# A change to a kernel

A Trainium2 kernel in raw Bass. Each change is traced through the code before it is run; then its result is given, and at the end why.

## The inputs

From the reference program:

~~~python
kernel_name = 'mk_macaron_d1_jaxref_r4_5ff95c'
~~~

The reference program's inputs, by name, type and shape:

~~~text
L0_attn_x: float32 [4, 2048, 256]
L0_attn_W_q: float32 [256, 256]
L0_attn_W_k: float32 [256, 256]
L0_attn_W_v: float32 [256, 256]
L0_attn_W_g: float32 [256, 256]
L0_attn_W_o: float32 [256, 256]
L0_attn_log_decay: float32 [256]
L0_ffn_norm_g: float32 [256]
L0_ffn_norm_b: float32 [256]
L0_ffn_slot_g: float32 [256]
L0_ffn_slot_b: float32 [256]
L0_ffn_scale: float32 [1]
L0_ffn_slot_embeds: float32 [16, 64, 256]
L0_ffn_Wg: float32 [16, 256, 512]
L0_ffn_bg: float32 [16, 512]
L0_ffn_Wu: float32 [16, 256, 512]
L0_ffn_bu: float32 [16, 512]
L0_ffn_Wd: float32 [16, 512, 256]
L0_ffn_bd: float32 [16, 256]
~~~

## The kernel

This version passes the check below. Parts that the changes do not touch are left out, as marked.

~~~python
import math
from collections import namedtuple
from contextlib import ExitStack
import concourse.bass as bass
from concourse import mybir
F32 = mybir.dt.float32
F32R = mybir.dt.float32r
ALU = mybir.AluOpType
ACT = mybir.ActivationFunctionType
AX_X = mybir.AxisListType.X
P = 128
B, T, D = 4, 2048, 256
E, S, F = 16, 64, 512
CHUNK = 32
EPS = 1e-5
KD = D // P
KF = F // P
SL = E * S
NSC = SL // P
GT = 4
GN = GT * P
NG = T // GN
BANK = 512
HB = SL // BANK
DMA = 16
AT_SLOTS = 34624
AT_ROW_MAX = AT_SLOTS + 4 * KD * SL * B
AT_LOGITS = AT_ROW_MAX + 4 * B * NG * GT
AT_EXP = AT_LOGITS + 4 * NG * NSC * GN
AT_PARTS = AT_EXP + 4 * NSC * GN + 28672
AT_SMALL = AT_PARTS + 32768
# ... lines 32 to 36 left out
    def sb(self, name, shape, dt=F32):
        return self.ctx.enter_context(self.nc.sbuf_tensor(self.tag + name, shape, dt))
    def ps(self, name, shape):
        return self.ctx.enter_context(self.nc.psum_tensor(self.tag + name, shape, F32))
    def sem(self, name):
        self.named[name] = self.nc.alloc_semaphore(self.tag + name)
        self.sems.append(self.named[name])
        return self.named[name]
# ... lines 45 to 48 left out
class Stage:
    def __init__(self, al, tag):
        self.al, self.tag, self.named = al, tag, {}
    def sb(self, name, shape, offset, dt=F32):
        return self.al.nc.alloc_sbuf_tensor_at(self.al.tag + self.tag + name, shape, dt, offset=offset)
    def row(self, offset, *tensors):
        made = []
        for name, shape, dt in tensors:
            made.append(self.sb(name, shape, offset, dt))
            offset += -(-4 * math.prod(shape[1:]) // 32) * 32
        return made
    def sem(self, name):
        self.named[name] = self.al.sem(self.tag + name)
        return self.named[name]
    def __getitem__(self, name):
        return self.named[name]
def rd(ap):
    return ap.bitcast(F32)
def dve_wait(dve, c, sem, value):
    dve.wait_ge(sem, value)
    dve.memset(c["dve_carrier"][:, :], 0.0)
# ... lines 70 to 110 stand in the diff
            pool.memset(c["minus_half"][:, :], -0.5).then_inc(const_done, 1)
            pool.memset(c["ident"][:, :], 0.0).then_inc(ident_zero, 1)
            pool.wait_ge(ident_zero, 1)
            pool.affine_select(out=c["ident"][:, :], in_=c["ident"][:, :], compare_op=ALU.not_equal, fill=1.0,
                               base=0, pattern=[[-1, P]], channel_multiplier=1).then_inc(const_done, 1)
            pool.wait_ge(mv_done, NSC)
            pool.tensor_scalar(var_eps[:, :], mv[:, :, 1], 1.0, EPS, ALU.mult, ALU.add).then_inc(var_done, 1)
# ... lines 118 to 204 stand in the diff
    xn_stored = [al.sem(f"xn_stored{i}") for i in range(2)]
    xback_loaded = [al.sem(f"xback_loaded{i}") for i in range(2)]
    lt_stored = [al.sem(f"lt_stored{g}") for g in range(NG)]
    stats_done, mv_done, var_done, rstd_done = (al.sem(n) for n in ("stats_done", "mv_done", "var_done", "rstd_done"))
    xn_by_act, minus_done, offset_done = al.sem("xn_by_act"), al.sem("minus_done"), al.sem("offset_done")
    xn_done, chunk_max, row_tr, row_max_done = (al.sem(n) for n in ("xn_done", "chunk_max", "row_tr", "row_max_done"))
    scaled, slots_done, last_slots_done = al.sem("scaled"), al.sem("slots_done"), al.sem("last_slots_done")
    xT_tr, xT_hi_done = al.sem("xT_tr"), al.sem("xT_hi_done")
    lo_by_dve, lo_by_pool = al.sem("lo_by_dve"), al.sem("lo_by_pool")
# ... lines 214 to 216 left out
    xs_hi_done, xs_done, dispatched, first_half = (al.sem(n) for n in ("xs_hi_done", "xs_done", "dispatched", "first_half"))
    tsum_done, inv_done, inv_stored, inv_loaded = (al.sem(n) for n in ("tsum_done", "inv_done", "inv_stored", "inv_loaded"))
    LAST = B * NG - 1
    HALF = NSC // 2
# ... lines 221 to 252 left out
    def sp_program(sp):
        x_g = x_in.rearrange("b (g p t) d -> (b g) p t d", g=NG, t=GT)
        def load_x(i, par):
            sp.dma_start(xin[par][:, :, :], x_g[i]).then_inc(x_loaded[par], DMA)
        def store_xn(i, par, b, g):
            wait_normalized(sp, i, b, g)
            sp.dma_start(xn_dram[i], xin[par][:, :, :]).then_inc(xn_stored[par], DMA)
        def load_back(i, par):
# ... lines 261 to 269 stand in the diff
        store_xn(1, 1, 0, 1)
        def emit(b, fill, drain):
# ... lines 272 to 306 left out
    def pool_program(pool):
        def norm_scale(i, par):
            pool_wait(pool, c, mv_done, GT * (i + 1))
            pool.tensor_scalar(var_eps[par][:, :], mv[par][:, :, 1], 1.0 + EPS, EPS * EPS,
                               ALU.mult, ALU.add).then_inc(var_done, 1)
            pool.wait_ge(var_done, i + 1)
            pool.tensor_tensor(rstd[par][:, :], var_eps[par][:, :], c["minus_half"][:, 0:GT],
                               ALU.pow).then_inc(rstd_done, 1)
# ... lines 315 to 327 left out
        def slot_shift(b, k, h):
            half = slots[:, k, h * (E // HB):(h + 1) * (E // HB), b - 1, :]
            pool.wait_ge(scaled, 3 + KD * HB * (b - 1) + KD * h + k + 1)
            pool.tensor_tensor(half, half, c["shift"][:, k:k + 1].unsqueeze(2).to_broadcast([P, E // HB, S]),
                               ALU.add).then_inc(slots_done, 1)
        def transposed_lo(i, par):
            for k in range(KD):
# ... lines 335 to 342 stand in the diff
            for g in range(NG):
                i = b * NG + g
# ... lines 345 to 366 left out
                if drain and fill and g == NG - 1:
                    for h in range(HB):
                        for k in range(KD):
                            slot_shift(b, k, h)
        batches(pool, emit)
    def dve_program(dve):
# ... lines 373 to 380 stand in the diff
            for t in range(GT):
                dve.bn_aggr(mv[par][:, t, :], stats[par][:, t, :]).then_inc(mv_done, 1)
        def transposed_lo(i, par, k):
            dve.wait_ge(xT_hi_done, KD * i + k + 1)
            dve.tensor_tensor(xT_lo[par][:, k, :], ps_t[k][:, :], rd(xT_hi[par][:, k, :]),
                              ALU.subtract).then_inc(lo_by_dve, 1)
# ... lines 387 to 403 left out
        def negative_max(b, i, j, h, drain):
# ... lines 405 to 407 left out
            half = slice(h * HALF, (h + 1) * HALF)
# ... lines 409 to 414 left out
        def exp_lo(j, t, h):
            n = HB * (GT * j + t) + h
            dve.wait_ge(e_hi_done, n + 1)
            dve.tensor_tensor(e_lo[t % 2][:, h * BANK:(h + 1) * BANK], ps_t[h][:, :],
                              rd(e_hi[t % 2][:, h * BANK:(h + 1) * BANK]), ALU.subtract).then_inc(e_lo_done, 1)
        def normalize(i):
            dve.wait_ge(rstd_done, i + 1)
            dve.wait_ge(mv_done, GT * (i + 1))
            for t in range(GT):
# ... lines 424 to 435 stand in the diff
            dve.wait_ge(tsum_done, 1 + b)
            dve.reciprocal(inv[:, :], tsum[:, :]).then_inc(inv_done, 1)
# ... lines 438 to 523 left out
    def act_program(act):
        def transposed_hi(i, par, k, keep):
            act.wait_ge(xT_tr, KD * i + k + 1)
            if keep:
                act.activation(xT[:, k, :], ps_t[k][:, :], ACT.Copy)
            act.activation(xT_hi[par][:, k, :], ps_t[k][:, :], ACT.Copy).then_inc(xT_hi_done, 1)
        def normalize(b, g, par, tiles=range(GT)):
            if exists(b, g, 2) and act_normalizes(b, g):
                for t in tiles:
                    if t == 0:
                        act.wait_ge(offset_done, by_act(b, g))
                    last = act.activation(xin[par][:, t, :], xin[par][:, t, :], ACT.Identity, bias=offset[par][:, t:t + 1],
                                          scale=rstd[par][:, t:t + 1])
                if t == GT - 1:
                    last.then_inc(xn_by_act, 1)
        def logits_out(b, g, i, sc, drain):
# ... lines 540 to 543 left out
            act.activation(lt[:, g, sc, :], ps_l[sc % 2][:, :], ACT.Identity,
                           bias=c["slot_shift"][:, sc:sc + 1]).then_inc(logit_out, 1)
        def exponentials(g, fill, chunks):
# ... lines 547 to 554 stand in the diff
                j = i - NG
                def evict(*chunks):
                    if fill:
                        for sc in chunks:
                            logits_out(b, g, i, sc, drain)
# ... lines 560 to 583 left out
                elif drain and fill:
# ... lines 585 to 588 left out
                    evict(0)
                    tokens_hi()
                    evict(1, 2)
# ... lines 592 to 599 stand in the diff
                        tokens_hi(0)
                        evict(4)
                        tokens_hi(1)
                    evict(*range(4 if g == 0 else 5, NSC - 2))
# ... lines 604 to 645 left out
    def pe_program(pe):
        def transpose_tokens(i, par, b, g):
            wait_normalized(pe, i, b, g)
            for k in range(KD):
                for t in range(GT):
                    mm = pe.transpose(ps_t[k][:, t * P:(t + 1) * P], xin[par][:, t, k * P:(k + 1) * P],
                                      c["ident"][:, :])
                mm.then_inc(xT_tr, 1)
# ... lines 654 to 676 left out
        def dispatch_half(b, g, j, t, h):
            start = g == 0 and t == 0
            stop = g == NG - 1 and t == GT - 1
            half = slice(h * BANK, (h + 1) * BANK)
# ... lines 681 to 692 left out
        def dispatch(b, g, j, t):
            pe.wait_ge(xs_done, 1 + GT * j + t + 1)
            for h in range(HB):
                dispatch_half(b, g, j, t, h)
# ... lines 697 to 703 stand in the diff
                j = i - NG
                begin = isinstance(b, int) and b == 0 and g == 0
                mm = (lambda sc: logits(b, g, i, g % 2, sc, begin)) if fill else (lambda sc: None)
                nxt = fill and exists(b, g, 1)
                late = fill and not begin and (not drain or g == 0)
                mm(0)
                if late:
                    if not drain:
                        mm(1)
                    transpose_row_max(i - 1, ps_t[0])
# ... lines 714 to 728 stand in the diff
                        mm(3)
                    if nxt and pool_makes_lo(b, g):
                        pe.wait_ge(xT_hi_done, KD * (i + 2))
                    elif nxt:
# ... lines 733 to 739 left out
                    if g > 0:
                        mm(3)
# ... lines 742 to 748 stand in the diff
                    if drain and not fill and g == 0 and t == 0:
                        pe.wait_ge(xs_done, 1 + GT * j + 1)
# ... lines 751 to 795 left out
    hi = {"g": (gu0[0], gu1[0]), "u": (gu0[1], gu1[1]), "d": (dn[0], dn[2])}
    lo = {"g": (gu0[2], gu1[2]), "u": (gu0[3], gu1[3]), "d": (dn[1], dn[3])}
# ... lines 798 to 807 left out
        al.sem(n) for n in ("max_hi_done", "max_lo_done", "max_tr", "max_out", "max_stored"))
# ... lines 809 to 1032 left out
def combine_stage(nc, c, al, banks, experts, x_in, x_out, logits_dram, max_rows_dram, eout):
# ... lines 1034 to 1049 left out
    xin, xout = (xin0, xin1), (xout0, xout1)
# ... lines 1051 to 1056 left out
    rows_loaded = [al.sem(f"rows_loaded{i}") for i in range(2)]
    x_loaded = [al.sem(f"x_loaded{i}") for i in range(2)]
    stored = [al.sem(f"stored{i}") for i in range(2)]
# ... lines 1060 to 1076 left out
        half = slice(h * NSC // 2, (h + 1) * NSC // 2)
# ... lines 1078 to 1105 left out
        x_g = x_in.rearrange("b (g p t) d -> (b g) p t d", g=NG, t=GT)
        y_g = x_out.rearrange("b (g p t) d -> (b g) p t d", g=NG, t=GT)
        def load_x(n, par):
            sp.dma_start(xin[par][:, :, :], x_g[n]).then_inc(x_loaded[par], DMA)
# ... lines 1110 to 1247 left out
    def pe_program(pe):
# ... lines 1249 to 1296 left out
                        mm = by_lo(i, bpar, t, sc)
                    mm.then_inc(mixed, 1)
# ... lines 1299 to 1309 stand in the diff
        steps, mask = al.sb("steps", [P, P]), al.sb("mask", [P, P])
# ... lines 1311 to 1317 stand in the diff
        qT, v = al.sb("qT", [P, KD, GN]), al.sb("v", [P, GT, D])
        gate = [al.sb(f"gate{i}", [P, KD, GN]) for i in range(2)]
        sc = al.sb("sc", [P, GT, P])
        o, o_hi, o_lo = al.sb("o", [P, KD, GN]), al.sb("o_hi", [P, KD, GN], F32R), al.sb("o_lo", [P, KD, GN], F32R)
        stats, mv = al.sb("stats", [P, GT, 6]), [al.sb(f"mv{i}", [P, GT, 2]) for i in range(2)]
        var_eps, rstd = al.sb("var_eps", [P, GT]), [al.sb(f"rstd{i}", [P, GT]) for i in range(2)]
        ps = [al.ps(f"ps{i}", [P, BANK]) for i in range(8)]
        ps_t, ps_q, ps_v, ps_g = ps[0:2], ps[2:4], ps[4:6], ps[6:8]
        def weights_block():
            with ExitStack() as wctx:
                wa = Scope(nc, wctx, tag + "w_")
                loaded, w_tr, hi_done, lo_done = (wa.sem(n) for n in ("loaded", "w_tr", "hi_done", "lo_done"))
                z_step, a_step, steps_done, mask_done = (wa.sem(n) for n in ("z_step", "a_step", "steps_done", "mask_done"))
                block = wctx.enter_context(nc.Block())
                jobs = [(n, k) for n in "mvgo" for k in range(KD)]
                @block.sync
                def _(sp):
                    for n in "qkvgo":
                        sp.dma_start(w_raw[n][:, :, :], prm["W_" + n].rearrange("(k p) d -> p k d", p=P)).then_inc(loaded, DMA)
                    sp.dma_start(ld[:, :], prm["log_decay"][0:1].rearrange("(a n) -> a n", a=1).to_broadcast([P, 1]))                      .then_inc(loaded, DMA)
# ... lines 1338 to 1377 left out
                def _(pe):
                    pe.wait_ge(loaded, 6 * DMA)
                    for n, (w, k) in enumerate(jobs):
                        cols = slice(k * P, (k + 1) * P)
                        for j in range(KD):
                            if w == "m":
                                mm = pe.matmul(ps[n][:, 0:D], w_raw["q"][:, j, cols], w_raw["k"][:, j, :],
                                               start=j == 0, stop=j == KD - 1)
                            else:
                                mm = pe.transpose(ps[n][:, j * P:(j + 1) * P], w_raw[w][:, j, cols], c["ident"][:, :])
# ... lines 1388 to 1400 stand in the diff
            emit(1, 1, True, 2)
            with eng.Fori(1, NGR // 2 - 1) as pair:
                for q in range(2):
                    emit(2 * pair + q, q, True, 2)
            emit(NGR - 2, 0, True, 1)
            emit(NGR - 1, 1, True, 0)
        @block.sync
        def _(sp):
            x_g = x_in.rearrange("b (g t p) d -> (b g) p t d", g=NG, t=GT)
            y_g = x_out.rearrange("b (g t p) d -> (b g) p t d", g=NG, t=GT)
            for n in range(2):
                sp.dma_start(xin[n][:, :, :], x_g[n]).then_inc(x_loaded[n], DMA)
            def emit(g, q, before, ahead):
                if ahead == 2:
                    sp.wait_ge(base_done, g + 1)
                    sp.dma_start(xin[q][:, :, :], x_g[g + 2]).then_inc(x_loaded[q], DMA)
                if before:
# ... lines 1418 to 1427 stand in the diff
                pool_wait(pool, c, mv_done, GT * (g + 1))
                pool.tensor_scalar(var_eps[:, :], mv[q][:, :, 1], 1.0, EPS, ALU.mult, ALU.add).then_inc(var_done, 1)
                pool.wait_ge(var_done, g + 1)
                pool.tensor_tensor(rstd[q][:, :], var_eps[:, :], c["minus_half"][:, 0:GT], ALU.pow).then_inc(rstd_done, 1)
            def residual(g, q, first):
# ... lines 1433 to 1435 left out
                pool.tensor_tensor(base[q][:, :, :], xin[q][:, :, :], xn[q][:, :, :], ALU.add).then_inc(base_done, 1)
            norm_scale(0, 0)
            residual(0, 0, True)
            def emit(g, q, before, ahead):
                if ahead >= 1:
# ... lines 1441 to 1446 stand in the diff
                dve.wait_ge(x_loaded[q], DMA * (g // 2 + 1))
                for t in range(GT):
                    dve.bn_stats(stats[:, t, :], xin[q][:, t, :]).then_inc(stats_done, 1)
                dve_wait(dve, c, stats_done, GT * (g + 1))
                for t in range(GT):
                    dve.bn_aggr(mv[q][:, t, :], stats[:, t, :]).then_inc(mv_done, 1)
            def normalize(g, q, first):
                dve.wait_ge(rstd_done, g + 1)
                dve.wait_ge(mv_done, GT * (g + 1))
                if not first:
                    dve.wait_ge(xT_tr, KD * (g - 1))
                    dve.wait_ge(base_done, g - 1)
                for t in range(GT):
                    last = dve.tensor_scalar(xn[q][:, t, :], xin[q][:, t, :], mv[q][:, t, 0:1],
                                             rstd[q][:, t:t + 1], ALU.subtract, ALU.mult)
                last.then_inc(xn_done, 1)
# ... lines 1463 to 1490 left out
            token_stats(0, 0)
            normalize(0, 0, True)
            tokens_lo(0, 0)
            def emit(g, q, before, ahead):
                if ahead >= 1:
# ... lines 1496 to 1512 stand in the diff
            def tokens_hi(g, q):
                for k in range(KD):
                    act.wait_ge(xT_tr, KD * g + k + 1)
                    act.activation(xT[q][:, k, :], ps_t[k][:, :], ACT.Copy).then_inc(xT_out, 1)
# ... lines 1517 to 1524 left out
            def emit(g, q, before, ahead):
# ... lines 1526 to 1533 left out
                if ahead >= 1:
                    tokens_hi(g + 1, 1 - q)
                for h in range(KD):
                    act.wait_ge(v_mm, KD * g + h + 1)
# ... lines 1538 to 1543 stand in the diff
            def three(out, a_hi, a_lo, b_hi, b_lo, start, stop):
                pe.matmul(out, a_hi, b_hi, start=start, stop=False)
                pe.matmul(out, a_hi, b_lo, start=False, stop=False)
                return pe.matmul(out, a_lo, b_hi, start=False, stop=stop)
            def transpose_tokens(g, q):
                pe.wait_ge(xn_done, g + 1)
                for k in range(KD):
                    for t in range(GT):
                        mm = pe.transpose(ps_t[k][:, t * P:(t + 1) * P], xn[q][:, t, k * P:(k + 1) * P], c["ident"][:, :])
                    mm.then_inc(xT_tr, 1)
# ... lines 1554 to 1577 left out
            def emit(g, q, before, ahead):
# ... lines 1579 to 1602 left out
                for t in range(GT):
                    cols = slice(t * P, (t + 1) * P)
                    for k in range(KD):
                        mm = pe.matmul(ps_g[0][:, cols], xT[q][:, k, cols], qT[:, k, cols],
# ... lines 1607 to 1619 stand in the diff
        route, experts, combine = Stage(al, "r_"), Stage(al, "e_"), Stage(al, "c_")
        slots = route.sb("slots", [P, KD, E, B, S], AT_SLOTS)
        neg_row_max = route.sb("neg_row_max", [P, B, NG, GT], AT_ROW_MAX)
        eout = experts.sb("eout", [P, B, NSC, D], AT_LOGITS)
        first_group, c_programs = combine_stage(nc, c, combine, banks, experts, x_in, x_out, scratch["logits"],
# ... lines 1625 to 1631 stand in the diff
        def _(sp):
            r_programs[0](sp)
# ... lines 1634 to 1655 left out
def macaron_kernel(nc, prm, out):
    with ExitStack() as ctx:
        al = Scope(nc, ctx, "")
        c = {n: al.sb(n, [P, w]) for n, w in (("ident", P), ("ones", P), ("minus_half", 8), ("dve_carrier", 1), ("pool_carrier", 2),
                                              ("gain", KD), ("shift", KD), ("slot_shift", NSC),
                                              ("biases", 2 * E * KF))}
        c["emb_hi"], c["emb_lo"] = al.sb("emb_hi", [P, KD, SL], F32R), al.sb("emb_lo", [P, KD, SL], F32R)
        scratch = {"logits": nc.dram_tensor("logits", (B * NG, P, NSC, GN), F32, kind="Internal").ap(),
                   "max_rows": nc.dram_tensor("max_rows", (2, B * NG, GN), F32, kind="Internal").ap(),
                   "inverse": nc.dram_tensor("inverse", (SL,), F32, kind="Internal").ap(),
# ... lines 1666 to 1675 stand in the diff
        "slot_embeds": "L0_ffn_slot_embeds", "Wg": "L0_ffn_Wg", "bg": "L0_ffn_bg", "Wu": "L0_ffn_Wu",
        "bu": "L0_ffn_bu", "Wd": "L0_ffn_Wd", "bd": "L0_ffn_bd"}
def kernel(**inputs):
# ... lines 1679 to 1683 left out
    arrays, prm = {}, {}
    for short, name in _INS.items():
        a = _np.ascontiguousarray(inputs[name])
        arrays[f"in_{name}"] = a
        prm[short] = nc.dram_tensor(f"in_{name}", a.shape, _mybir.dt.from_np(a.dtype), kind="ExternalInput").ap()
# ... lines 1689 to 1692 left out
~~~

## The check

Each version is built for the chip and then run in the instruction-level simulator with its race detector on. The run must end, and the outputs must be finite and agree with the reference within bounds. A version can fail by a data race, a semaphore race, a deadlock, NaN or inf, wrong values, a read of memory that it has not written, or a refusal by the build. The simulator fills memory that was never written with NaN and refuses most reads of bytes that still belong to an earlier tile.

## Change 1, to the kernel above

~~~diff
--- before.py
+++ after.py
@@ -70,41 +70,103 @@
 def pool_wait(pool, c, sem, value, col=0):
     pool.wait_ge(sem, value)
     pool.tensor_tensor(c["pool_carrier"][:, col:col + 1], c["minus_half"][:, 0:1], c["minus_half"][:, 0:1], ALU.add)
-def setup_stage(nc, c, prm):
+def token_places(al, tag):
+    st = Stage(al, tag)
+    place = AT_EXP + 4 * NSC * GN
+    xin = st.row(place, *((f"xin{i}", [P, GT, D], F32) for i in range(2)))
+    xT_hi = st.row(place + 12288, *((f"xT_hi{i}", [P, KD, GN], F32R) for i in range(2)))
+    xT_lo = st.row(place + 20480, *((f"xT_lo{i}", [P, KD, GN], F32R) for i in range(2)))
+    stats0, stats1, mv0, mv1, var_eps0, var_eps1, rstd0, rstd1 = st.row(
+        AT_SMALL, ("stats0", [P, GT, 6], F32), ("stats1", [P, GT, 6], F32), ("mv0", [P, GT, 2], F32), ("mv1", [P, GT, 2], F32),
+        ("var_eps0", [P, GT], F32), ("var_eps1", [P, GT], F32), ("rstd0", [P, GT], F32), ("rstd1", [P, GT], F32))
+    return Tokens(xin, xT_hi, xT_lo, (stats0, stats1), (mv0, mv1), (var_eps0, var_eps1), (rstd0, rstd1))
+def first_tokens(al, c, tag, tk, x_in, banks):
+    x_g = x_in.rearrange("b (g p t) d -> (b g) p t d", g=NG, t=GT)
+    loaded = [al.sem(f"{tag}loaded{i}") for i in range(2)]
+    stats_done, mv_done, var_done, rstd_done, xn_done, tr_done, hi_done, lo_done = (
+        al.sem(tag + n) for n in ("stats_done", "mv_done", "var_done", "rstd_done", "xn_done", "tr_done", "hi_done", "lo_done"))
+    def load(sp, i):
+        sp.dma_start(tk.xin[i][:, :, :], x_g[i]).then_inc(loaded[i], DMA)
+    def all_loaded(sp):
+        for s in loaded:
+            sp.wait_ge(s, DMA)
+    def statistics(dve):
+        dve.wait_ge(loaded[0], DMA)
+        for t in range(GT):
+            dve.bn_stats(tk.stats[0][:, t, :], tk.xin[0][:, t, :]).then_inc(stats_done, 1)
+        dve_wait(dve, c, stats_done, GT)
+        for t in range(GT):
+            dve.bn_aggr(tk.mv[0][:, t, :], tk.stats[0][:, t, :]).then_inc(mv_done, 1)
+    def scale(pool):
+        pool_wait(pool, c, mv_done, GT)
+        pool.tensor_scalar(tk.var_eps[0][:, :], tk.mv[0][:, :, 1], 1.0 + EPS, EPS * EPS, ALU.mult, ALU.add).then_inc(var_done, 1)
+        pool.wait_ge(var_done, 1)
+        pool.tensor_tensor(tk.rstd[0][:, :], tk.var_eps[0][:, :], c["minus_half"][:, 0:GT], ALU.pow).then_inc(rstd_done, 1)
+    def normalize(dve):
+        dve.wait_ge(rstd_done, 1)
+        dve.wait_ge(mv_done, GT)
+        for t in range(GT):
+            dve.tensor_scalar(tk.xin[0][:, t, :], tk.xin[0][:, t, :], tk.mv[0][:, t, 0:1], tk.rstd[0][:, t:t + 1],
+                              ALU.subtract, ALU.mult).then_inc(xn_done, 1)
+    def transpose(pe):
+        pe.wait_ge(xn_done, GT)
+        for k in range(KD):
+            for t in range(GT):
+                mm = pe.transpose(banks[k][:, t * P:(t + 1) * P], tk.xin[0][:, t, k * P:(k + 1) * P], c["ident"][:, :])
+            mm.then_inc(tr_done, 1)
+    def hi(act):
+        for k in range(KD):
+            act.wait_ge(tr_done, k + 1)
+            act.activation(tk.xT_hi[0][:, k, :], banks[k][:, :], ACT.Copy).then_inc(hi_done, 1)
+    def lo(dve, k):
+        dve.wait_ge(hi_done, k + 1)
+        dve.tensor_tensor(tk.xT_lo[0][:, k, :], banks[k][:, :], rd(tk.xT_hi[0][:, k, :]), ALU.subtract).then_inc(lo_done, 1)
+    return FirstTokens(load, all_loaded, statistics, scale, normalize, transpose, hi, lo)
+def setup_stage(nc, c, prm, tk):
     with ExitStack() as ctx:
         al = Scope(nc, ctx, "su_")
-        emb = al.sb("emb", [P, NSC, D])
-        slot_g, slot_b, scale = al.sb("slot_g", [P, D]), al.sb("slot_b", [P, D]), al.sb("scale", [P, 1])
+        emb, product = al.sb("emb", [P, NSC, D]), al.sb("product", [P, NSC, D])
+        slot_g, slot_b, norm_b, scale = (al.sb(n, [P, w]) for n, w in (("slot_g", D), ("slot_b", D), ("norm_b", D), ("scale", 1)))
+        columns = al.sb("columns", [P, 2, KD])
+        gains, offsets, scaled_gain = al.sb("gains", [P, KD]), al.sb("offsets", [P, KD]), al.sb("scaled_gain", [P, KD])
+        both_g, both_b = al.sb("both_g", [P, D]), al.sb("both_b", [P, D])
+        shift_sum, shift_all = al.sb("shift_sum", [P, NSC]), al.sb("shift_all", [P, 1])
+        weights = al.sb("weights", [P, KD, SL])
         bias_rows = al.sb("bias_rows", [E * KF, 2, P])
         stats, mv = al.sb("stats", [P, NSC, 6]), al.sb("mv", [P, NSC, 2])
         var_eps, rstd = al.sb("var_eps", [P, NSC]), al.sb("rstd", [P, NSC])
-        norm_g, norm_b, shifted = al.sb("norm_g", [P, D]), al.sb("norm_b", [P, D]), al.sb("shifted", [P, NSC, D])
-        tr = [al.ps(f"tr{i}", [P, BANK]) for i in range(2)]
-        loads, const_done, ident_zero = al.sem("loads"), al.sem("const_done"), al.sem("ident_zero")
-        stats_done, mv_done, var_done = al.sem("stats_done"), al.sem("mv_done"), al.sem("var_done")
-        rstd_done, emb_step, emb_done = al.sem("rstd_done"), al.sem("emb_step"), al.sem("emb_done")
-        tr_done, hi_done, lo_done = al.sem("tr_done"), al.sem("hi_done"), al.sem("lo_done")
+        tr = [al.ps(f"tr{i}", [P, BANK]) for i in range(KD * HB + KD + 1)]
+        emb_loaded = [al.sem(f"emb_loaded{i}") for i in range(4)]
+        columns_loaded, rows_loaded, bias_loaded = al.sem("columns_loaded"), al.sem("rows_loaded"), al.sem("bias_loaded")
+        const_done, ident_zero, gain_step, row_step = (al.sem(n) for n in ("const_done", "ident_zero", "gain_step", "row_step"))
+        stats_done, mv_done, var_done, rstd_done = (al.sem(n) for n in ("stats_done", "mv_done", "var_done", "rstd_done"))
+        emb_done, product_done, sum_done, shift_done = (al.sem(n) for n in ("emb_done", "product_done", "sum_done", "shift_done"))
+        tr_done, weights_done, hi_done, lo_done = (al.sem(n) for n in ("tr_done", "weights_done", "hi_done", "lo_done"))
         bias_tr, bias_done = al.sem("bias_tr"), al.sem("bias_done")
+        tokens = first_tokens(al, c, "next_", tk, prm["x"], tr[KD * HB:KD * HB + KD])
+        units = [(h, k) for h in range(HB) for k in range(KD)]
+        PER = NSC // 4
         block = ctx.enter_context(nc.Block())
-        LOADS = 8 + 2 * KD
         def row(v):
             return v.rearrange("(a n) -> a n", a=1).to_broadcast([P, v.shape[0]])
         @block.sync
         def _(sp):
-            sp.dma_start(emb[:, :, :], prm["slot_embeds"].rearrange("e s d -> (e s) d")
-                         .rearrange("(t p) d -> p t d", p=P)).then_inc(loads, DMA)
-            sp.dma_start(slot_g[:, :], row(prm["slot_g"])).then_inc(loads, DMA)
-            sp.dma_start(slot_b[:, :], row(prm["slot_b"])).then_inc(loads, DMA)
-            sp.dma_start(scale[:, :], row(prm["scale"])).then_inc(loads, DMA)
-            sp.dma_start(norm_g[:, :], row(prm["norm_g"])).then_inc(loads, DMA)
-            sp.dma_start(norm_b[:, :], row(prm["norm_b"])).then_inc(loads, DMA)
-            for name, v in (("gain", "norm_g"), ("shift", "norm_b")):
-                for k in range(KD):
-                    sp.dma_start(c[name][:, k:k + 1], prm[v][k * P:(k + 1) * P].rearrange("(p a) -> p a", a=1))\
-                      .then_inc(loads, DMA)
+            slots = prm["slot_embeds"].rearrange("e s d -> (e s) d").rearrange("(t p) d -> p t d", p=P)
+            for i in range(4):
+                sp.dma_start(emb[:, i * PER:(i + 1) * PER, :], slots[:, i * PER:(i + 1) * PER, :]).then_inc(emb_loaded[i], DMA)
+            tokens.load(sp, 0)
+            sp.dma_start(scale[:, :], row(prm["scale"])).then_inc(columns_loaded, DMA)
+            for place, v in ((c["gain"][:, :], "norm_g"), (columns[:, 0, :], "slot_g"), (columns[:, 1, :], "slot_b"),
+                             (c["shift"][:, :], "norm_b")):
+                sp.dma_start(place.unsqueeze(2), prm[v].rearrange("(k p a) -> p k a", p=P, a=1),
+                             allow_slow_non_contiguous=True).then_inc(columns_loaded, DMA)
+            for place, v in ((slot_g, "slot_g"), (norm_b, "norm_b"), (slot_b, "slot_b")):
+                sp.dma_start(place[:, :], row(prm[v])).then_inc(rows_loaded, DMA)
+            tokens.load(sp, 1)
             for i, name in enumerate(("bg", "bu")):
-                sp.dma_start(bias_rows[:, i, :], prm[name].rearrange("e (c p) -> (e c) p", p=P)).then_inc(loads, DMA)
-            sp.wait_ge(loads, LOADS * DMA)
+                sp.dma_start(bias_rows[:, i, :], prm[name].rearrange("e (c p) -> (e c) p", p=P)).then_inc(bias_loaded, DMA)
+            tokens.all_loaded(sp)
+            sp.wait_ge(bias_loaded, 2 * DMA)
         @block.gpsimd
         def _(pool):
             pool.memset(c["ones"][:, :], 1.0).then_inc(const_done, 1)
@@ -118,87 +180,105 @@
             pool.wait_ge(var_done, 1)
             pool.wait_ge(const_done, 3)
             pool.tensor_tensor(rstd[:, :], var_eps[:, :], c["minus_half"][:, 0:NSC], ALU.pow).then_inc(rstd_done, 1)
+            pool.wait_ge(columns_loaded, 5 * DMA)
+            pool.tensor_scalar(scaled_gain[:, :], c["gain"][:, :], scale[:, 0:1], 0.0, ALU.mult, ALU.add).then_inc(gain_step, 1)
+            pool.wait_ge(gain_step, 1)
+            pool.tensor_tensor(gains[:, :], scaled_gain[:, :], columns[:, 0, :], ALU.mult).then_inc(gain_step, 1)
+            pool.tensor_tensor(offsets[:, :], scaled_gain[:, :], columns[:, 1, :], ALU.mult).then_inc(gain_step, 1)
+            tokens.scale(pool)
+            pool.wait_ge(rows_loaded, 3 * DMA)
+            pool.tensor_tensor(both_g[:, :], slot_g[:, :], norm_b[:, :], ALU.mult).then_inc(row_step, 1)
+            pool.tensor_tensor(both_b[:, :], slot_b[:, :], norm_b[:, :], ALU.mult).then_inc(row_step, 1)
+            for h in range(HB):
+                half = slice(h * NSC // HB, (h + 1) * NSC // HB)
+                pool.wait_ge(row_step, 1)
+                pool.wait_ge(emb_done, (h + 1) * NSC // HB)
+                pool.tensor_tensor(product[:, half, :], emb[:, half, :], both_g[:, :].unsqueeze(1).to_broadcast([P, NSC // HB, D]),
+                                   ALU.mult).then_inc(product_done, 1)
         @block.vector
         def _(dve):
-            dve.wait_ge(loads, LOADS * DMA)
+            def embeds_lo(n):
+                h, k = units[n]
+                half = slice(h * BANK, (h + 1) * BANK)
+                dve.wait_ge(hi_done, n + 1)
+                dve.tensor_tensor(c["emb_lo"][:, k, half], weights[:, k, half], rd(c["emb_hi"][:, k, half]),
+                                  ALU.subtract).then_inc(lo_done, 1)
+            def shift_sums(h):
+                half = slice(h * NSC // HB, (h + 1) * NSC // HB)
+                dve.wait_ge(product_done, h + 1)
+                dve.tensor_reduce(shift_sum[:, half], product[:, half, :], AX_X, ALU.add).then_inc(sum_done, 1)
             for t in range(NSC):
+                if t % PER == 0:
+                    dve.wait_ge(emb_loaded[t // PER], DMA)
                 dve.bn_stats(stats[:, t, :], emb[:, t, :]).then_inc(stats_done, 1)
             for t in range(NSC):
                 dve.wait_ge(stats_done, t + 1)
                 dve.bn_aggr(mv[:, t, :], stats[:, t, :]).then_inc(mv_done, 1)
+            tokens.statistics(dve)
             dve.wait_ge(rstd_done, 1)
             dve.wait_ge(mv_done, NSC)
             for t in range(NSC):
                 dve.tensor_scalar(emb[:, t, :], emb[:, t, :], mv[:, t, 0:1], rstd[:, t:t + 1],
-                                  ALU.subtract, ALU.mult).then_inc(emb_step, 1)
-            dve.wait_ge(emb_step, NSC)
-            dve.tensor_tensor(emb[:, :, :], emb[:, :, :], slot_g[:, :].unsqueeze(1).to_broadcast([P, NSC, D]),
-                              ALU.mult).then_inc(emb_step, 1)
-            dve.wait_ge(emb_step, NSC + 1)
-            dve.tensor_tensor(emb[:, :, :], emb[:, :, :], slot_b[:, :].unsqueeze(1).to_broadcast([P, NSC, D]),
-                              ALU.add).then_inc(emb_step, 1)
-            dve.wait_ge(emb_step, NSC + 2)
-            dve.tensor_scalar(emb[:, :, :], emb[:, :, :], scale[:, 0:1], None, ALU.mult).then_inc(emb_step, 1)
-            dve.wait_ge(emb_step, NSC + 3)
-            dve.tensor_tensor(shifted[:, :, :], emb[:, :, :], norm_b[:, :].unsqueeze(1).to_broadcast([P, NSC, D]),
-                              ALU.mult).then_inc(emb_step, 1)
-            dve.tensor_tensor(emb[:, :, :], emb[:, :, :], norm_g[:, :].unsqueeze(1).to_broadcast([P, NSC, D]),
-                              ALU.mult).then_inc(emb_done, 1)
-            dve.wait_ge(emb_step, NSC + 4)
-            dve.tensor_reduce(c["slot_shift"][:, :], shifted[:, :, :], AX_X, ALU.add).then_inc(emb_step, 1)
-            for n in range(KD * HB):
-                k, h = n // HB, n % HB
-                dve.wait_ge(hi_done, n + 1)
-                dve.tensor_tensor(c["emb_lo"][:, k, h * BANK:(h + 1) * BANK], tr[n % 2][:, :],
-                                  rd(c["emb_hi"][:, k, h * BANK:(h + 1) * BANK]), ALU.subtract).then_inc(lo_done, 1)
+                                  ALU.subtract, ALU.mult).then_inc(emb_done, 1)
+            tokens.normalize(dve)
+            embeds_lo(0)
+            embeds_lo(1)
+            dve.wait_ge(row_step, 2)
+            dve.tensor_reduce(shift_all[:, :], both_b[:, :], AX_X, ALU.add).then_inc(sum_done, 1)
+            shift_sums(0)
+            embeds_lo(2)
+            embeds_lo(3)
+            for k in range(KD):
+                tokens.lo(dve, k)
+            shift_sums(1)
+            dve.wait_ge(sum_done, 1 + HB)
+            dve.tensor_scalar(c["slot_shift"][:, :], shift_sum[:, :], shift_all[:, 0:1], scale[:, 0:1],
+                              ALU.add, ALU.mult).then_inc(shift_done, 1)
         @block.tensor
         def _(pe):
             pe.wait_ge(const_done, 3)
-            pe.wait_ge(emb_done, 1)
-            for n in range(KD * HB):
-                k, h = n // HB, n % HB
-                if n >= 2:
-                    pe.wait_ge(lo_done, n - 1)
+            for n, (h, k) in enumerate(units):
+                pe.wait_ge(emb_done, (h + 1) * NSC // HB)
                 for j in range(BANK // P):
-                    mm = pe.transpose(tr[n % 2][:, j * P:(j + 1) * P], emb[:, h * (BANK // P) + j, k * P:(k + 1) * P],
+                    mm = pe.transpose(tr[n][:, j * P:(j + 1) * P], emb[:, h * (BANK // P) + j, k * P:(k + 1) * P],
                                       c["ident"][:, :])
                 mm.then_inc(tr_done, 1)
-            pe.wait_ge(lo_done, KD * HB)
+            tokens.transpose(pe)
+            pe.wait_ge(bias_loaded, 2 * DMA)
             for i in range(2):
-                mm = pe.transpose(tr[0][:, i * E * KF:(i + 1) * E * KF], bias_rows[:, i, :],
+                mm = pe.transpose(tr[-1][:, i * E * KF:(i + 1) * E * KF], bias_rows[:, i, :],
                                   c["ident"][0:E * KF, 0:E * KF])
             mm.then_inc(bias_tr, 1)
         @block.scalar
         def _(act):
-            for n in range(KD * HB):
-                k, h = n // HB, n % HB
+            act.wait_ge(gain_step, 3)
+            for n, (h, k) in enumerate(units):
+                half = slice(h * BANK, (h + 1) * BANK)
                 act.wait_ge(tr_done, n + 1)
-                act.activation(c["emb_hi"][:, k, h * BANK:(h + 1) * BANK], tr[n % 2][:, :], ACT.Copy).then_inc(hi_done, 1)
+                act.activation(weights[:, k, half], tr[n][:, :], ACT.Identity, bias=offsets[:, k:k + 1],
+                               scale=gains[:, k:k + 1]).then_inc(weights_done, 1)
+                act.wait_ge(weights_done, n + 1)
+                act.activation(c["emb_hi"][:, k, half], weights[:, k, half], ACT.Copy).then_inc(hi_done, 1)
+            tokens.hi(act)
             act.wait_ge(bias_tr, 1)
-            act.activation(c["biases"][:, :], tr[0][:, 0:2 * E * KF], ACT.Copy).then_inc(bias_done, 1)
-def route_stage(c, al, banks, experts, x_in, slots, neg_row_max, logits_dram, xn_dram, inv_dram):
+            act.activation(c["biases"][:, :], tr[-1][:, 0:2 * E * KF], ACT.Copy).then_inc(bias_done, 1)
+def route_stage(c, al, tk, banks, experts, x_in, x_stored, slots, neg_row_max, logits_dram, xn_dram, inv_dram):
     lt = al.sb("lt", [P, NG, NSC, GN], AT_LOGITS)
     et = al.sb("et", [P, NSC, GN], AT_EXP)
     place = AT_EXP + 4 * NSC * GN
-    xin = al.row(place, *((f"xin{i}", [P, GT, D], F32) for i in range(2)))
+    xin, xT_hi, xT_lo, stats, mv, var_eps, rstd = tk
     over_chunks = al.sb("over_chunks", [P, 2, GN], place + 8192)
-    xT_hi = al.row(place + 12288, *((f"xT_hi{i}", [P, KD, GN], F32R) for i in range(2)))
-    xT_lo = al.row(place + 20480, *((f"xT_lo{i}", [P, KD, GN], F32R) for i in range(2)))
     xback = al.row(AT_PARTS, *((f"xback{i}", [P, GT, D], F32) for i in range(2)))
     xs_hi = al.row(AT_PARTS + 8192, *((f"xs_hi{i}", [P, D], F32R) for i in range(2)))
     xs_lo = al.row(AT_PARTS + 10240, *((f"xs_lo{i}", [P, D], F32R) for i in range(2)))
     e_hi = al.row(AT_PARTS + 12288, *((f"e_hi{i}", [P, SL], F32R) for i in range(2)))
     e_lo = al.row(AT_PARTS + 20480, *((f"e_lo{i}", [P, SL], F32R) for i in range(2)))
     inv_rows = al.sb("inv_rows", [P, SL], AT_PARTS + 28672)
-    stats0, stats1, mv0, mv1, var_eps0, var_eps1, rstd0, rstd1, gmax, gsum, neg_max, tsum, inv, \
-        minus_mean0, minus_mean1, offset0, offset1 = al.row(
-        AT_SMALL, ("stats0", [P, GT, 6], F32), ("stats1", [P, GT, 6], F32), ("mv0", [P, GT, 2], F32), ("mv1", [P, GT, 2], F32),
-        ("var_eps0", [P, GT], F32), ("var_eps1", [P, GT], F32), ("rstd0", [P, GT], F32), ("rstd1", [P, GT], F32),
-        ("gmax", [P, NSC, NG], F32), ("gsum", [P, NSC, NG], F32), ("neg_max", [P, NSC], F32), ("tsum", [P, NSC], F32),
+    gmax, gsum, neg_max, tsum, inv, minus_mean0, minus_mean1, offset0, offset1 = al.row(
+        AT_SMALL + 512, ("gmax", [P, NSC, NG], F32), ("gsum", [P, NSC, NG], F32), ("neg_max", [P, NSC], F32), ("tsum", [P, NSC], F32),
         ("inv", [P, NSC], F32), ("minus_mean0", [P, GT], F32), ("minus_mean1", [P, GT], F32),
         ("offset0", [P, GT], F32), ("offset1", [P, GT], F32))
     minus_mean, offset = (minus_mean0, minus_mean1), (offset0, offset1)
-    stats, mv, var_eps, rstd = (stats0, stats1), (mv0, mv1), (var_eps0, var_eps1), (rstd0, rstd1)
     xT = al.sb("xT", [P, KD, GN], AT_SMALL + 2048)
     ps_l, ps_t, ps_s = banks[0:2], banks[2:4], banks[4:8]
     x_loaded = [al.sem(f"x_loaded{i}") for i in range(2)]
@@ -261,9 +341,9 @@
             sp.wait_ge(xs_done, 1 + GT * (i - NG))
             sp.wait_ge(xn_stored[par], DMA * ((i + 1 - NG) // 2 + 1))
             sp.dma_start(xback[par][:, :, :], xn_dram[i + 1 - NG]).then_inc(xback_loaded[par], DMA)
-        load_x(0, 0)
-        load_x(1, 1)
         store_xn(0, 0, 0, 0)
+        for s, value in x_stored:
+            sp.wait_ge(s, value)
         sp.wait_ge(xT_tr, KD)
         sp.wait_ge(xn_stored[0], DMA)
         load_x(2, 0)
@@ -335,8 +415,8 @@
                 pool.wait_ge(xT_hi_done, KD * i + k + 1)
                 pool.tensor_tensor(xT_lo[par][:, k, :], xT[:, k, :], rd(xT_hi[par][:, k, :]),
                                    ALU.subtract).then_inc(lo_by_pool, 1)
-        pool.sem_inc(xs_done, 1)
-        norm_scale(0, 0)
+        for s in (xs_done, var_done, rstd_done):
+            pool.sem_inc(s, 1)
         norm_scale(1, 1)
         def emit(b, fill, drain):
             first = isinstance(b, int) and b == 0
@@ -373,8 +453,11 @@
         for s in (tsum_done, e_lo_done):
             dve.sem_inc(s, 1)
         dve.sem_inc(scaled, 3)
+        for s, count in ((stats_done, GT), (mv_done, GT), (xn_done, 1), (lo_by_dve, KD)):
+            dve.sem_inc(s, count)
         def token_stats(i, par):
-            dve.wait_ge(x_loaded[par], DMA * (i // 2 + 1))
+            if not (isinstance(i, int) and i < 2):
+                dve.wait_ge(x_loaded[par], DMA * (i // 2))
             for t in range(GT):
                 dve.bn_stats(stats[par][:, t, :], xin[par][:, t, :]).then_inc(stats_done, 1)
             dve_wait(dve, c, stats_done, GT * (i + 1))
@@ -424,12 +507,8 @@
                 last = dve.tensor_scalar(xin[i][:, t, :], xin[i][:, t, :], mv[i][:, t, 0:1],
                                          rstd[i][:, t:t + 1], ALU.subtract, ALU.mult)
             last.then_inc(xn_done, 1)
-        token_stats(0, 0)
         token_stats(1, 1)
-        normalize(0)
         normalize(1)
-        for k in range(KD):
-            transposed_lo(0, 0, k)
         def inverse_sums(b, j):
             dve.wait_ge(exp_done, NSC * (j + 1))
             dve.tensor_reduce(tsum[:, :], gsum[:, :, :], AX_X, ALU.add).then_inc(tsum_done, 1)
@@ -547,8 +626,7 @@
             for sc in chunks:
                 act.activation(exp_of(g, fill)[:, sc, :], lt[:, g, sc, :], ACT.Exp, bias=neg_max[:, sc:sc + 1],
                                accum_out=gsum[:, sc, g:g + 1]).then_inc(exp_done, 1)
-        for k in range(KD):
-            transposed_hi(0, 0, k, False)
+        act.sem_inc(xT_hi_done, KD)
         def emit(b, fill, drain):
             for g in range(NG):
                 i = b * NG + g
@@ -592,8 +670,9 @@
                 elif fill:
                     evict(0)
                     if g == 0:
+                        evict(1)
                         tokens_hi()
-                        evict(1, 2, 3)
+                        evict(2, 3)
                     else:
                         evict(1, 2)
                         evict(3)
@@ -697,7 +776,7 @@
         pe.sem_inc(dispatched, 2)
         for s in (e_tr, row_tr):
             pe.sem_inc(s, 1)
-        transpose_tokens(0, 0, 0, 0)
+        pe.sem_inc(xT_tr, KD)
         def emit(b, fill, drain):
             for g in range(NG):
                 i = b * NG + g
@@ -714,15 +793,19 @@
                     mm(1 if drain else 2)
                     if not drain:
                         mm(3)
+                if begin:
+                    mm(1)
+                    mm(2)
+                    mm(3)
                 if nxt:
                     if not begin:
                         pe.wait_ge(row_max_done, i)
                     if drain:
                         pe.wait_ge(e_lo_done, 1 + HB * GT * j)
                     transpose_tokens(i + 1, (g + 1) % 2, b + (g + 1) // NG, (g + 1) % NG)
-                if not late:
+                if not late and not begin:
                     mm(1)
-                if not late or drain:
+                if (not late or drain) and not begin:
                     mm(2)
                 if drain and fill:
                     if g == 0:
@@ -742,7 +825,7 @@
                 elif drain and g == 0:
                     pe.wait_ge(exp_done, NSC * (j + 1))
                     transpose_exp(j, g, 0, fill, (1,))
-                elif not late:
+                elif not late and not begin:
                     mm(3)
                 mm(4)
                 for t in range(GT):
@@ -1299,11 +1382,12 @@
         batches(pe, emit)
     return FirstGroup(load_first, make_ones, first_shifts, first_spread), \
         (sp_program, pool_program, dve_program, act_program, pe_program)
-def attention_stage(nc, c, tag, prm, x_in, x_out):
+def attention_stage(nc, c, tag, prm, x_in, x_out, stored, tk):
     NGR = B * NG
     with ExitStack() as ctx:
         al = Scope(nc, ctx, tag)
         w_raw = {n: al.sb(f"w_{n}", [P, KD, D]) for n in "qkvgo"}
+        xout = [al.sb(f"xout{i}", [P, GT, D]) for i in range(2)]
         w_hi = {n: al.sb(f"hi_{n}", [P, KD, D], F32R) for n in "mvgo"}
         w_lo = {n: al.sb(f"lo_{n}", [P, KD, D], F32R) for n in "mvgo"}
         ld, zcol = al.sb("ld", [P, 1]), al.sb("zcol", [P, 6])
@@ -1311,7 +1395,6 @@
         xin = [al.sb(f"xin{i}", [P, GT, D]) for i in range(2)]
         xn = [al.sb(f"xn{i}", [P, GT, D]) for i in range(2)]
         base = [al.sb(f"base{i}", [P, GT, D]) for i in range(2)]
-        xout = [al.sb(f"xout{i}", [P, GT, D]) for i in range(2)]
         xT_hi = [al.sb(f"xT_hi{i}", [P, KD, GN], F32R) for i in range(2)]
         xT_lo = [al.sb(f"xT_lo{i}", [P, KD, GN], F32R) for i in range(2)]
         xT = [al.sb(f"xT{i}", [P, KD, GN]) for i in range(2)]
@@ -1388,13 +1471,13 @@
                         mm.then_inc(w_tr, 1)
         weights_block()
         x_loaded = [al.sem(f"x_loaded{i}") for i in range(2)]
-        stored = [al.sem(f"stored{i}") for i in range(2)]
         names = ("stats_done", "mv_done", "var_done", "rstd_done", "xn_done", "base_done", "xT_tr", "xT_hi_done",
                  "xT_lo_done", "xT_out", "q_mm", "q_out", "gate_mm", "gate_done", "v_mm", "v_out",
                  "s_mm", "s_masked", "o_mm", "o_gated", "o_hi_done", "o_lo_done", "y_mm", "y_done")
         (stats_done, mv_done, var_done, rstd_done, xn_done, base_done, xT_tr, xT_hi_done,
          xT_lo_done, xT_out, q_mm, q_out, gate_mm, gate_done, v_mm, v_out,
          s_mm, s_masked, o_mm, o_gated, o_hi_done, o_lo_done, y_mm, y_done) = (al.sem(n) for n in names)
+        tokens = first_tokens(al, c, "next_", tk, x_out, ps_q)
         block = ctx.enter_context(nc.Block())
         def groups(eng, emit):
             emit(0, 0, False, 2)
@@ -1418,10 +1501,12 @@
                     sp.wait_ge(y_done, KD * g)
                     sp.dma_start(y_g[g - 1], xout[1 - q][:, :, :]).then_inc(stored[1 - q], DMA)
             groups(sp, emit)
+            for i, s in enumerate(stored):
+                sp.wait_ge(s, 1 + DMA)
+                tokens.load(sp, i)
             sp.wait_ge(y_done, KD * NGR)
             sp.dma_start(y_g[NGR - 1], xout[1][:, :, :]).then_inc(stored[1], DMA)
-            for s in stored:
-                sp.wait_ge(s, 1 + NGR // 2 * DMA)
+            tokens.all_loaded(sp)
         @block.gpsimd
         def _(pool):
             def norm_scale(g, q):
@@ -1441,6 +1526,7 @@
                     norm_scale(g + 1, 1 - q)
                     residual(g + 1, 1 - q, not before)
             groups(pool, emit)
+            tokens.scale(pool)
         @block.vector
         def _(dve):
             def token_stats(g, q):
@@ -1496,17 +1582,23 @@
                     token_stats(g + 1, 1 - q)
                 if ahead >= 1:
                     normalize(g + 1, 1 - q, not before)
+                if ahead == 0:
+                    tokens.statistics(dve)
                 if before:
                     gated(g - 1, 1 - q)
                     gated_lo(g - 1)
                 if ahead >= 1:
                     tokens_lo(g + 1, 1 - q)
+                else:
+                    tokens.normalize(dve)
                 if before:
                     finish(g - 1, 1 - q, isinstance(g, int) and g <= 2)
                 scores(g)
             groups(dve, emit)
+            tokens.lo(dve, 0)
             gated(NGR - 1, 1)
             gated_lo(NGR - 1)
+            tokens.lo(dve, 1)
             finish(NGR - 1, 1, False)
         @block.scalar
         def _(act):
@@ -1538,6 +1630,7 @@
                     act.activation(v[:, 2 * h:2 * h + 2, :], ps_v[h][:, :].rearrange("p (t d) -> p t d", d=D),
                                    ACT.Copy).then_inc(v_out, 1)
             groups(act, emit)
+            tokens.hi(act)
             gated_hi(NGR - 1)
         @block.tensor
         def _(pe):
@@ -1607,13 +1700,16 @@
                                        start=k == 0, stop=k == KD - 1)
                 mm.then_inc(s_mm, 1)
             groups(pe, emit)
+            tokens.transpose(pe)
             mix_values(NGR - 1)
             pe.wait_ge(o_lo_done, KD * NGR)
             pe.wait_ge(y_done, KD * (NGR - 1))
             rows(ps_t, o_hi, o_lo, "o", y_mm)
 FirstExpert = namedtuple("FirstExpert", "load_first first_gate_up first_up_lo first_down first_in_hi first_in_lo second_gate_up second_gate_lo")
 FirstGroup = namedtuple("FirstGroup", "load_first make_ones first_shifts first_spread")
-def feed_forward(nc, c, tag, prm, x_in, x_out, scratch):
+Tokens = namedtuple("Tokens", "xin xT_hi xT_lo stats mv var_eps rstd")
+FirstTokens = namedtuple("FirstTokens", "load all_loaded statistics scale normalize transpose hi lo")
+def feed_forward(nc, c, tag, prm, tk, x_in, x_stored, x_out, scratch):
     with ExitStack() as ctx:
         al = Scope(nc, ctx, tag)
         banks = [al.ps(f"bank{i}", [P, BANK]) for i in range(8)]
@@ -1625,7 +1721,7 @@
                                                 scratch["max_rows"], eout)
         first_expert, e_programs = expert_stage(nc, c, experts, banks, route, first_group, prm, slots, eout, neg_row_max,
                                                 scratch["max_rows"])
-        r_programs = route_stage(c, route, banks, first_expert, x_in, slots, neg_row_max, scratch["logits"],
+        r_programs = route_stage(c, route, tk, banks, first_expert, x_in, x_stored, slots, neg_row_max, scratch["logits"],
                                  scratch["normalized"], scratch["inverse"])
         block = ctx.enter_context(nc.Block())
         @block.sync
@@ -1666,10 +1762,12 @@
                    "normalized": nc.dram_tensor("normalized", (B * NG, P, GT, D), F32, kind="Internal").ap()}
         x_a = nc.dram_tensor("x_after_ffn", (B, T, D), F32, kind="Internal").ap()
         x_b = nc.dram_tensor("x_after_attention", (B, T, D), F32, kind="Internal").ap()
-        setup_stage(nc, c, prm)
-        feed_forward(nc, c, "f1", prm, prm["x"], x_a, scratch)
-        attention_stage(nc, c, "at_", prm, x_a, x_b)
-        feed_forward(nc, c, "f2", prm, x_b, out, scratch)
+        first, second = token_places(al, "t1_"), token_places(al, "t2_")
+        b_stored = [al.sem(f"b_stored{i}") for i in range(2)]
+        setup_stage(nc, c, prm, first)
+        feed_forward(nc, c, "f1", prm, first, prm["x"], (), x_a, scratch)
+        attention_stage(nc, c, "at_", prm, x_a, x_b, b_stored, second)
+        feed_forward(nc, c, "f2", prm, second, x_b, [(s, 1 + B * NG // 2 * DMA) for s in b_stored], out, scratch)
 _INS = {"x": "L0_attn_x", "W_q": "L0_attn_W_q", "W_k": "L0_attn_W_k", "W_v": "L0_attn_W_v", "W_g": "L0_attn_W_g",
         "W_o": "L0_attn_W_o", "log_decay": "L0_attn_log_decay", "norm_g": "L0_ffn_norm_g", "norm_b": "L0_ffn_norm_b",
         "slot_g": "L0_ffn_slot_g", "slot_b": "L0_ffn_slot_b", "scale": "L0_ffn_scale",
~~~

### Trace

1. The diff, in order.
- `token_places` puts xin, xT_hi, xT_lo and the small statistics at fixed offsets. `first_tokens` builds load, statistics, scale, normalize, transpose, hi and lo for group 0.
- `setup_stage` uses seven PSUM tensors, split load semaphores, a `weights` buffer, the row-sum form of `slot_shift`, and the token helpers.
- `route_stage` takes `tk` and moves gmax and the rest to `AT_SMALL + 512`. It drops the group 0 work, seeds semaphores instead, adds waits on `x_stored`, and reorders `evict` and `mm` for `begin`.
- `attention_stage` moves `xout` early and takes `stored` and `tk`. It inserts token calls on all five engines.
- `macaron_kernel` creates both token sets and `b_stored`.

2. Setup, PSUM and waits. `tr` has KD*HB + KD + 1 = 4+2+1 = 7 tensors of one bank. Units use tr[0..3], tokens tr[4..5] and the biases tr[6], so no bank is reused. DVE `tokens.statistics` waits `loaded[0]` ≥ 16; SP issues that load right after the four embed loads, with no wait before it. Pool computes the embed rstd, waits `columns_loaded` 80 (scale plus four columns, 5*16), gives gain_step 1, 2, 3, then `tokens.scale` waits mv_done 4. DVE's token aggregates precede its wait on the embed rstd, so no cycle forms.

3. Setup, second half. ACT waits gain_step 3, then tr_done n+1. PE waits emb_done 4 for h=0 and 8 for h=1. Pool product h=0 waits emb_done 4, with both counts supplied before `embeds_lo`. DVE `shift_sums(0)` waits product_done 1, which needs only emb_done 4 and row_step 1. `embeds_lo(2)` needs hi_done 3, from PE and ACT, which before it wait for no DVE count beyond emb_done 8. The algebra also holds: (sum(n·slot_g·norm_b) + sum(slot_b·norm_b))·scale equals the old slot shift. Setup ends.

4. Seeds in `route_stage`. Removed group 0 work gave stats_done 4, mv_done 4, xn_done 1, lo_by_dve 2, var_done 1, rstd_done 1, xT_hi_done 2 and xT_tr 2. The added `sem_inc` calls supply exactly those. In `token_stats`, i=2 waits DMA*1 on x_loaded[0], whose first load is now `load_x(2, 0)`. The counts match.

5. PE `begin` order. PE now runs mm(0), mm(1), mm(2), mm(3), then `transpose_tokens(1, ...)`. If mm(3) reuses ps_l[1], it needs chunk 1 evicted. ACT now does evict(0), evict(1), tokens_hi, evict(2, 3), so chunk 1 leaves before ACT waits for the transposes. The later mm(1), mm(2) and mm(3) are guarded by `not begin`, so none runs twice. The ordering closes.

6. Where do the second token buffers lie relative to the attention buffers? AT_ROW_MAX = 34624+32768 = 67392, AT_LOGITS = 67648, AT_EXP = 133184, and the token place is 149568. Attention's stack tensors: w_raw 10240, xout 8192, w_hi and w_lo 16384, ld and zcol 64, steps and mask 1024, which makes 35904. Then xin, xn and base 24576 (60480), xT_hi, xT_lo and xT 24576 (85056), qT and v 8192, gate 8192, sc 2048 (103488), and o, o_hi, o_lo 12288 (115776). The statistics add 256, so 116032. If the stack starts where the constants end, near AT_SLOTS, the end is about 150656, above 149568. The start address is not printed. The constants take 18112 bytes and the passing layout already reaches 211008+2048+4096 = 217152, which suggests a 16 KiB reserve at the bottom. On that reading, token xin[0] overlaps the tail of o_lo and the statistics. This stays a strong suspicion, live only if the load is ever issued.

7. When is the attention token load issued? SP code: `groups(sp, emit)`, then `for i, s in enumerate(stored): sp.wait_ge(s, 1 + DMA)` and `tokens.load(sp, i)`. `groups` with NGR = 16 runs emit 0, 1, a loop over 2..13, emit(14, 0, True, 1) and emit(15, 1, True, 0). For g=15, `before` is true, so SP executes `sp.wait_ge(y_done, KD * g)`, that is y_done ≥ 30, then stores group 14. Only after that does it reach the token load.

8. Who brings y_done to 30? The count is KD = 2 per group: SP's last wait is KD*NGR = 32. DVE runs `finish(g - 1, 1 - q, ...)` inside emit(g), and `finish(NGR - 1, 1, False)` after groups. The body of `finish` is left out. The full Pool emit is printed and only scales and adds residuals, and `finish` is the step after gating on DVE whose first groups are treated specially. Thus y_done reaches 2 after emit(1), 28 after emit(14) (finish(13)), and 30 only after finish(14) in emit(15).

9. DVE emit(15) in order. `ahead` is 0, so token_stats and normalize are skipped. Then comes `if ahead == 0: tokens.statistics(dve)`, whose first line is `dve.wait_ge(loaded[0], DMA)`. After it come gated(14), gated_lo(14), tokens.normalize(dve), and only then finish(14). The Trainium skill's PSUM page states that the VectorE queue is strict FIFO, so gated(14) and finish(14) cannot pass that wait.

10. The cycle. DVE waits for loaded[0] ≥ 16. That increment comes only from SP's `tokens.load(sp, 0)`, which sits behind SP's wait for y_done ≥ 30. y_done stands at 28 until group 14's output is formed. Does another producer of y_done escape it? Even if the final increment came from another engine, group 14's output needs o_lo(14), produced by `gated_lo(14)` on DVE, and that too is behind the blocked statistics. PE's last lines confirm the dependence: `pe.wait_ge(o_lo_done, KD * NGR)` precedes the rows of group 15. The cycle holds without the hidden body.

11. Could an early load break it? `first_tokens` issues nothing itself, `loaded` is fresh for the `at_` scope, and no `sem_inc` seeds it. Nothing in the printed SP emit loads tokens earlier. The first load's own wait, stored[0] ≥ 17, is satisfied early, so it is not the blocker; program order on SP is.

12. Weighing. Setup and the first feed-forward close as printed. The space overlap of step 6 needs the token load to be issued, which the cycle prevents. The cycle at emit(15) depends on no timing and occurs on every schedule. The forecast is that the run stops in attention, with DVE waiting on loaded[0] and SP on y_done.

Verdict before the run: it deadlocks (chance of passing: 4 in 100).

### Result

The version deadlocked.

~~~text
DeadlockException: Deadlock detected!
simulate(): machine quiescent with 62 timeline(s) still parked — deadlock:
  core 0 I-10864: parked on SemWait { wait: SyncWait { sync_type: semaphore, id: 127, ant_name: Some("at_y_done"), wait_mode: sem_ge_imm, wait_value: Some(30), wait_reg: None }, receive_overhead_ns: 0 }
  core 0 I-10945: parked on SemWait { wait: SyncWait { sync_type: semaphore, id: 131, ant_name: Some("at_next_mv_done"), wait_mode: sem_ge_imm, wait_value: Some(4), wait_reg: None }, receive_overhead_ns: 35 }
  core 0 I-11226: parked on SemWait { wait: SyncWait { sync_type: semaphore, id: 128, ant_name: Some("at_next_loaded0"), wait_mode: sem_ge_imm, wait_value: Some(16), wait_reg: None }, receive_overhead_ns: 7 }
[cut]
~~~

## Trying a fix

Step 10 found it: SP is parked on `at_y_done` at 30, DVE on `at_next_loaded0` at 16, and Pool on `at_next_mv_done` at 4 behind DVE; the message is cut. The load must precede SP's last `before` wait. Once live, it makes step 6's overlap real, so `sc` also leaves the stack here.

~~~diff
--- before.py
+++ after.py
@@ -1401,5 +1401,5 @@
         qT, v = al.sb("qT", [P, KD, GN]), al.sb("v", [P, GT, D])
         gate = [al.sb(f"gate{i}", [P, KD, GN]) for i in range(2)]
-        sc = al.sb("sc", [P, GT, P])
+        sc = Stage(al, "").sb("sc", [P, GT, P], AT_PARTS)
         o, o_hi, o_lo = al.sb("o", [P, KD, GN]), al.sb("o_hi", [P, KD, GN], F32R), al.sb("o_lo", [P, KD, GN], F32R)
         stats, mv = al.sb("stats", [P, GT, 6]), [al.sb(f"mv{i}", [P, GT, 2]) for i in range(2)]
@@ -1498,11 +1498,12 @@
                     sp.wait_ge(base_done, g + 1)
                     sp.dma_start(xin[q][:, :, :], x_g[g + 2]).then_inc(x_loaded[q], DMA)
+                if ahead == 0:
+                    for i, s in enumerate(stored):
+                        sp.wait_ge(s, 1 + DMA)
+                        tokens.load(sp, i)
                 if before:
                     sp.wait_ge(y_done, KD * g)
                     sp.dma_start(y_g[g - 1], xout[1 - q][:, :, :]).then_inc(stored[1 - q], DMA)
             groups(sp, emit)
-            for i, s in enumerate(stored):
-                sp.wait_ge(s, 1 + DMA)
-                tokens.load(sp, i)
             sp.wait_ge(y_done, KD * NGR)
             sp.dma_start(y_g[NGR - 1], xout[1][:, :, :]).then_inc(stored[1], DMA)
~~~

After emit(14) SP can issue both token loads, since groups 0 and 1 were stored long before; DVE then passes `statistics` and reaches `finish(14)`. Moving the 2048 bytes of `sc` to `AT_PARTS`, free in attention, brings the likely stack end from 150656 to 148608, below 149568. The left risks are the unprinted bank of `mix_values`, which may meet the tokens in `ps_q`, and unseen races in the second feed-forward. Chance of passing: 77 in 100.

The patched version passed the check.

The run confirms that the two edits, the move of `sc` and the move of the loads, pass together, in the simulator and not on a chip. The load under `ahead == 0` cures the cycle, and the next stage's first tokens are still prepared during attention's last trip. The move of the loads was not tested alone, so the overlap of step 6 stays unproven; that `AT_PARTS` is free in attention rests partly on left-out lines. By the printed order the load could also stand in trip 14, under `ahead == 1`.

## Why change 1 failed

The deciding rule comes from the code and the PSUM page of the Trainium skill: VectorE's queue is strict FIFO, so work for group 14 cannot pass an earlier wait in that queue. SP likewise reaches a load only after the waits that its program puts before it.

Before the change no attention engine waited for a next-stage load. DVE's last trips depended only on work within attention, and the waits on `stored` at SP's end held back no other engine of that stage. A chip would hang too, since each engine obeys the same program order.

The trace in hindsight. The forecast of a deadlock was right. Steps 7 to 10 decided it: SP's wait for 30 stands before the load, and DVE's wait for the load stands before group 14. Step 8 inferred the body of `finish` from left-out lines. The result confirms the wait for 30 but does not print the value 28.

Step 6 rested on an unprinted start address. Its sum recounts to 116032 bytes and, from 34624, an end at 150656, which is 1088 above 149568. No run shows that overlap. In the patched version `sc` takes no stack space, so from the same start the end would be 148608, below the token place.

To carry over. When work for a next stage is inserted into the last trips of a pipelined loop, compare the trip in which the in-order consumer first waits for the load with the producer's program order. Wherever the load is placed, it must not stand behind a wait that can be satisfied only by work that the consumer does after its own wait for the load.
